# A change to a kernel

A Trainium2 kernel in raw Bass. Each change is traced through the code before it is run; then its result is given, and at the end why.

## The inputs

The reference program's inputs, by name, type and shape:

~~~text
x: float32 [64, 64, 128]
ctx_1024: float32 [64, 64, 128]
g_xattn: float32 [2]
g_ffn: float32 [2]
L0_xattn_Wq: float32 [128, 128]
L0_xattn_Wk: float32 [128, 128]
L0_xattn_Wv: float32 [128, 128]
L0_xattn_Wo: float32 [128, 128]
L0_ffn_ln1_w: float32 [2, 128]
L0_ffn_ln1_b: float32 [2, 128]
L0_ffn_ln2_w: float32 [2, 128]
L0_ffn_ln2_b: float32 [2, 128]
L0_ffn_wq: float32 [2, 128, 128]
L0_ffn_wk: float32 [2, 128, 128]
L0_ffn_wv: float32 [2, 128, 128]
L0_ffn_wo: float32 [2, 128, 128]
L0_ffn_bq: float32 [2, 128]
L0_ffn_bk: float32 [2, 128]
L0_ffn_bv: float32 [2, 128]
L0_ffn_bo: float32 [2, 128]
L0_ffn_gate_w: float32 [2, 128, 8]
L0_ffn_gate_b: float32 [2, 8]
L0_ffn_e_w1: float32 [2, 8, 128, 512]
L0_ffn_e_b1: float32 [2, 8, 512]
L0_ffn_e_w2: float32 [2, 8, 512, 128]
L0_ffn_e_b2: float32 [2, 8, 128]
L1_xattn_Wi_w: float32 [8, 384]
L1_xattn_Wi_b: float32 [8]
L1_xattn_Wf_w: float32 [8, 384]
L1_xattn_Wf_b: float32 [8]
L1_xattn_gn_w: float32 [128]
L1_xattn_gn_b: float32 [128]
L1_ffn_weight_int8: int8 [128, 128]
L1_ffn_weight_scale: float32 [128, 1]
L1_ffn_bias: float32 [128]
~~~

## The kernel

This version passes the check below. Parts that the changes do not touch are left out, as marked.

~~~python
from contextlib import ExitStack
import concourse.bass as bass
from concourse import mybir
P = 128
NSEQ, SEQ, D = 64, 64, 128
TOK = NSEQ * SEQ
NT = TOK // P
SPT = P // SEQ
HEADS, HD = 16, 8
MH, MHD = 8, 16
NE, DFF = 8, 512
CH = DFF // P
# ... lines 13 to 18 left out
VBUFS = 4
# ... lines 20 to 24 left out
XBUFS = 4
# ... lines 26 to 44 left out
def seen(eng, sem, value):
    if isinstance(value, int) and value <= 0:
        return
    eng.wait_ge(sem, value)
def capped(value, most):
    return min(value, most) if isinstance(value, int) else value
# ... lines 51 to 70 left out
def build(nc, A, out):
    with ExitStack() as ctx:
# ... lines 73 to 120 left out
        before = sb("before", [NSEQ, NSEQ])
# ... lines 122 to 144 left out
        vst = sb("vst", [P, VBUFS, SPT, HEADS // 2, 2, HD + 1])
# ... lines 146 to 148 left out
        work = sb("work", [P, 2 * CH * BLK])
# ... lines 150 to 156 left out
        ty = work[:, 7 * DFF:7 * DFF + XBUFS * D].rearrange("p (b n) -> p b n", b=XBUFS)
# ... lines 158 to 207 left out
        xg = sb("xg", [P, XBUFS, D])
        tb1s = sb("tb1s", [P, XBUFS, CH])
        tb2s = sb("tb2s", [P, XBUFS, D])
# ... lines 211 to 236 left out
        bn_done stat_link vare_ready std_ready rstd_ready xn_ready xt_ready xts_ready ctx_used
        scores_begun proj_ready k_ready qk_ready kbd_ready vbd_ready scores_ready max_ready shifted_ready probs_ready
        pt_ready pts_ready yt_ready yts_ready o_ready recip_ready y_ready outp_ready x_updated bias_added
        pre_tr pre_sb logits_ps logits_sb route_link route_exp mask_ready rank_ps slot_link onehots_ready inv_used rows_known xa_stored turn_tr turn_x turn_w1 turn_w2 turn_hid turn_gelu turn_out turn_y first_added xg0_loaded xg1_loaded xg2_loaded xg3_loaded y0_stored y1_stored y2_stored y3_stored in0_loaded in1_loaded in2_loaded in3_loaded hmean_ready seqlog_ready
        place_ps place_link tables_ready w1s_ready w2s_ready hs_ready quad_hid quad_gelu quad_out quad_added
# ... lines 242 to 247 left out
        S = {n: sem(n) for n in names.split()}
# ... lines 249 to 255 left out
        ATT = {"x": 0, 0: NT, 1: 2 * NT, "m": 3 * NT}
        TB = {"x": 0, 0: NT, 1: 2 * NT, "m": 3 * NT}
        UPD = {"x": 0, 0: NT, 1: 4 * NT, "m": 5 * NT}
# ... lines 259 to 311 left out
        def _(sp):
# ... lines 313 to 337 left out
            def turn_store(t, par, slot_):
                sp.wait_ge(S["turn_y"], t + 1)
                sp.dma_start(y_d[bass.ds(t * TURN, TURN), :], ty[:, slot_, :]).then_inc(y_stored[slot_], 16)
            pipeline(sp, [(0, turn_store, XBUFS)], NTURN)
            sp.wait_ge(S["x_updated"], UPD[0] + NT + 2 * NT)
# ... lines 343 to 354 left out
        def _(pool):
# ... lines 356 to 374 left out
            for half in range(2):
                for slot in range(VBUFS):
# ... lines 377 to 409 left out
                fresh(pool.memset(lower[:, :], 1.0))
                select(lower[:, :], [[1, P]], -1, -1)
                fresh(pool.iota(col_no[:, :], pattern=[[1, P]], base=0, channel_multiplier=0,
                                allow_small_or_imprecise_dtypes=True))
                fresh(pool.iota(turn_col[:, :], pattern=[[1, NTURN]], base=0, channel_multiplier=0,
                                allow_small_or_imprecise_dtypes=True))
                fresh(pool.iota(row_no[:, :], pattern=[[P, NT]], base=0, channel_multiplier=1,
                                allow_small_or_imprecise_dtypes=True))
                fresh(pool.iota(turn_no[:, :, :], pattern=[[1, NTURN], [0, NE]], base=0, channel_multiplier=0,
                                allow_small_or_imprecise_dtypes=True))
                fresh(pool.memset(sum_a[:, :, :], 0.0))
                fresh(pool.memset(sum_b[:, :, :], 0.0))
                fresh(pool.iota(iota8[:, :, :], pattern=[[0, NT], [1, NE]], base=0, channel_multiplier=0,
                                allow_small_or_imprecise_dtypes=True))
                fresh(pool.memset(before[:, :], 1.0))
                select(before[:, :], [[1, NSEQ]], -1, -1)
                fresh(pool.memset(ones_seq[:, :], 1.0))
                fresh(pool.iota(place_no[:, :], pattern=[[1, PLACES]], base=0, channel_multiplier=0,
                                allow_small_or_imprecise_dtypes=True))
                fresh(pool.iota(pair_no[:, :, :], pattern=[[1, NQUAD], [0, NE]], base=0, channel_multiplier=0,
                                allow_small_or_imprecise_dtypes=True))
                fresh(pool.iota(dump_col[:, :], pattern=[[0, NQUAD], [SEQ, QUAD]], base=TOK, channel_multiplier=0,
                                allow_small_or_imprecise_dtypes=True))
                fresh(pool.iota(col_off[:, :], pattern=[[0, NQUAD], [-SEQ, QUAD]], base=-TOK, channel_multiplier=SEQ,
                                allow_small_or_imprecise_dtypes=True))
                fresh(pool.memset(inner_all[:, TOK:TOK + QN], 0.0))
                fresh(pool.memset(h_all[:, TOK:TOK + QN], 0.0))
                fresh(pool.memset(upto_a[:, :], 0.0))
                fresh(pool.memset(upto_b[:, :], 0.0))
                CONSTS.append(n[0])
# ... lines 440 to 446 stand in the diff
                                               kmask[:, :, :], ALU.mult)
                    i.then_inc(S["kbd_ready"], 1)
                return fn
            def bias_step(l):
                def fn(t, par):
                    pool.wait_ge(S["xn_ready"], (SELF0, SELF1)[l] + t + 1)
                    pool.tensor_tensor(tile(inner, t), tile(inner, t), obias[:, l, :], ALU.add
                                       ).then_inc(S["bias_added"], 1)
                return fn
            def gather(t):
                seen(pool, S["turn_tr"], t + 1 - XBUFS)
                pool.indirect_dma_start(xg[:, t % XBUFS, :], None, x_d,
                                        bass.IndirectOffsetOnAxis(row_from[:, t:t + 1], 0)
                                        ).then_inc(xg_loaded[t % XBUFS], 16)
            def fetch(t):
                for c, dst in enumerate((y_first, y_second)):
                    pool.indirect_dma_start(tile(dst, t), None, y_d, bass.IndirectOffsetOnAxis(slot_of[:, c, t:t + 1], 0)
                                            ).then_inc(in_loaded[t // (NT // 4)], 16)
            pipeline(pool, [(2, kbd_step(ATT["x"]))])
            other_constants()
            pool.wait_ge(S["setup_copied"], 8)
            pipeline(pool, [(2, kbd_step(ATT[0])), (3, bias_step(0))])
            pool.wait_ge(S["rows_known"], 1)
            pool.wait_ge(S["xa_stored"], 16)
            for t in range(NTURN):
                gather(t)
            pool.wait_ge(S["turn_out"], NTURN)
            for b in range(XBUFS):
                pool.wait_ge(y_stored[b], 16 * len(range(b, NTURN, XBUFS)))
            for t in range(NT):
# ... lines 477 to 493 left out
            def store_xct(t, par):
                pool.wait_ge(S["xts_ready"], TB["m"] + t + 1)
# ... lines 496 to 502 left out
            def kbd16_step(t, par):
                seen(pool, S["scores_ready"], ATT["m"] + t - 1)
# ... lines 505 to 508 left out
                i.then_inc(S["kbd_ready"], 1)
            def vbd16_step(t, par):
                pool.wait_ge(dup_loaded[par], arrived(t, par, 32))
                seen(pool, S["o_ready"], ATT["m"] + t - 1)
# ... lines 513 to 527 left out
                               ).then_inc(S["xb_ready"], 1)
            pool.wait_ge(S["xn_ready"], NORM1 + NT)
            pool.tensor_tensor(x3, x3, rowb[:, R_B1:R_B1 + D].unsqueeze(1).to_broadcast([P, NT, D]), ALU.add
                               ).then_inc(S["xb_ready"], 1)
            pool.wait_ge(S["xb_ready"], 2)
            def finish(t, par):
                pool.wait_ge(S["o1_ready"], t + 1)
                seen(pool, out_stored[par], arrived(t, par, 16) - 16)
                pool.tensor_tensor(o3[:, par, :], o1[:, par, :], x_res[:, bass.ds(t * QW, QW)], ALU.add
                                   ).then_inc(S["o3_ready"], 1)
            pipeline(pool, [(0, finish)], NT // QT)
        @block.scalar
        def _(act):
            for dst, src in small_loads[N_WLOADS // 2:]:
                act.dma_start(dst, src).then_inc(S["weights_loaded"], 16)
            act.dma_start(b2b[:, :, :], A["L0_ffn_e_b2"][0:1, :, :].to_broadcast([P, NE, D])).then_inc(S["b2b_loaded"], 16)
            k = [0]
            def copied(dst, src):
                k[0] += 1
                act.wait_ge(S["setup_t"], k[0])
                nc.scalar.copy(dst, src).then_inc(S["setup_copied"], 1)
            copied(wx[:, :, :].rearrange("p a d -> p (a d)"), ps_s[:, 0:4 * D])
            copied(rowb[:, 512:532], ps_v[:, 0:20])
            act.wait_ge(S["setup_copied"], 2)
            nc.scalar.activation(tg[:, :], rowb[:, R_G:R_G + 4], ACT.Tanh).then_inc(S["setup_copied"], 1)
            def late_setup():
                copied(vec_t[:, :], ps_t[:, 0:78])
                copied(wg_t[:, :, :].rearrange("p a d -> p (a d)"), ps_o[:, 0:48])
                copied(rowb[:, 0:512], ps_a[:, 0:512])
                copied(w8t[:, :], ps_x[:, 0:P])
                copied(obias[:, :, :].rearrange("p l d -> p (l d)"), ps_t[:, 0:2 * D])
# ... lines 559 to 567 stand in the diff
                        i = nc.scalar.copy(xcts[:, par, :, :].rearrange("p a k -> p (a k)"), ps_x[:, 0:2 * P])
                    else:
                        i = nc.scalar.activation(xts[:, par, :], ps_x[:, 0:P], ACT.Identity,
                                                 bias=vec(vk + 1, l), scale=vec(vk, l))
                    i.then_inc(S["xts_ready"], 1)
                return fn
# ... lines 574 to 593 stand in the diff
                                           ps_a[h_, 2 * P:3 * P].rearrange("p (s j d) -> p s j d", s=SPT, d=HD))
                    i.then_inc(S["vbd_ready"], 1)
                return fn
# ... lines 597 to 616 stand in the diff
                pipeline(act, [(L_OUT, evac_yt(base)), (L_WEIGH, evac_pt(base)), (2, evac_qkv(base, l), VBUFS),
                               (1, evac_t(base, l, None if l is None else 0, l is None)),
                               (L_SCORES, exp_step(base))])
            def pre_affine(g):
                act.wait_ge(S["pre_tr"], g + 1)
                seen(act, S["logits_ps"], g - 1)
                nc.scalar.activation(hx[:, g % 2, :], (ps_x, ps_a)[g % 2][:, :], ACT.Identity, bias=vec(3, 0),
                                     scale=vec(2, 0)).then_inc(S["pre_sb"], 1)
            def seq_affine(g):
                act.wait_ge(S["pre_tr"], NB + g + 1)
                nc.scalar.activation(h_t[:, g * BLK:(g + 1) * BLK], (ps_x, ps_a)[g % 2][:, :], ACT.Identity,
# ... lines 628 to 639 stand in the diff
                i.then_inc(S["turn_gelu"], 1)
            def row_std(k):
                act.wait_ge(S["vare_ready"], k + 1)
                nc.scalar.activation(std[:, :], vare[:, :], ACT.Sqrt).then_inc(S["std_ready"], 1)
            row_std(0)
            act.wait_ge(S["pool_const"], CONSTS[1])
            attention("x", None)
            row_std(1)
            late_setup()
            def route_exp(l, nr, nt):
                act.wait_ge(S["route_link"], ROUTE_AT(l, ROUTE_EXP))
                nc.scalar.activation(e21[0:nr, 0:nt], e21[0:nr, 0:nt], ACT.Exp).then_inc(S["route_exp"], 1)
            row_std(2)
            attention(0, 0)
            row_std(3)
            for g in range(NB):
                pre_affine(g)
            route_exp(0, P, NT)
            pipeline(act, [(1, turn_affine), (2, turn_gelu, XBUFS)], NTURN)
            row_std(4)
            attention(1, 1)
            row_std(5)
            for g in range(NB):
                seq_affine(g)
            route_exp(1, NSEQ, 1)
            def first_weights(t, par):
                seen(act, S["quad_hid"], t - 1)
                e = act.value_load(expert_of[0:1, bass.ds(t, 1)], min_val=0, max_val=NE - 1)
                nc.scalar.copy(w1s[:, par, :].unsqueeze(1), w1[:, bass.ds(e, 1), :])
                seen(act, S["quad_gelu"], t - 1)
                nc.scalar.copy(b1s[:, par, :], vec_t[:, bass.ds(e * CH + (14 + NE * CH), CH)]
                               ).then_inc(S["w1s_ready"], 1)
            def quad_gelu(t, par):
# ... lines 673 to 677 left out
                i.then_inc(S["quad_gelu"], 1)
            act.wait_ge(S["ffn_w_loaded"], 16 * 4)
            act.wait_ge(S["tables_ready"], 1)
            pipeline(act, [(2, quad_gelu), (0, first_weights)], NQUAD, 2)
# ... lines 682 to 687 left out
            def query_copy(t, par):
                if isinstance(t, int) and t == 0:
                    act.wait_ge(S["xct_stored"], NT)
                seen(act, S["scores_ready"], ATT["m"] + t - 1)
# ... lines 692 to 700 left out
            def evac_ctil(t, par):
                act.wait_ge(S["pt_ready"], ATT["m"] + t + 1)
                seen(act, S["o_ready"], ATT["m"] + t - 1)
                nc.scalar.copy(probs_t[:, par, 0:512], (ps_a, ps_x)[par][:, :]).then_inc(S["pts_ready"], 1)
            def store_o(t, par):
                act.wait_ge(S["o_ready"], ATT["m"] + t + 1)
# ... lines 707 to 726 left out
                nc.scalar.activation(q8[:, par, :], qb[:, par, :], ACT.Identity, bias=magic[:, :]
                                     ).then_inc(S["q8_ready"], 1)
            def evac_q8(t, par):
                act.wait_ge(S["q8t_ps"], t + 1)
                seen(act, S["acc8_ready"], t - 1)
                nc.scalar.copy(q8t[:, par, :], q8ps[par]).then_inc(S["q8t_ready"], 1)
            pipeline(act, [(3, evac_q8), (1, unshift)], NT // QT)
        @block.tensor
        def _(pe):
            pe.wait_ge(S["pool_const"], CONSTS[0])
            pe.wait_ge(S["weights_loaded"], 16 * N_WLOADS)
            def mm(o, a, b, start=True, stop=True):
                return nc.tensor.matmul(o, a, b, start=start, stop=stop, skip_group_check=True)
            for k in range(4):
                i = nc.tensor.transpose(ps_s[:, k * D:(k + 1) * D], wraw[:, k, :], ident[:, :])
            i.then_inc(S["setup_t"], 1)
            mm(ps_v[:, 0:20], ones_row[:, :], rows[:, 512:532]).then_inc(S["setup_t"], 1)
            pe.wait_ge(S["setup_copied"], 2)
            def late_setup():
                nc.tensor.transpose(ps_t[:, 0:78], vecs[:, :], ident[0:78, 0:78]).then_inc(S["setup_t"], 1)
                for k in range(3):
                    i = nc.tensor.transpose(ps_o[:, k * 16:(k + 1) * 16], wg_raw[:, k, :], ident[0:16, 0:16])
                i.then_inc(S["setup_t"], 1)
                mm(ps_a[:, 0:512], ones_row[:, :], rows[:, 0:512]).then_inc(S["setup_t"], 1)
                pe.wait_ge(S["dve_setup"], 1)
                nc.tensor.transpose(ps_x[:, 0:P], w8f[:, :], ident[:, :]).then_inc(S["setup_t"], 1)
                pe.wait_ge(S["setup_copied"], 4)
                for l in range(LAYERS):
                    mm(ps_t[:, l * D:(l + 1) * D], vec(6, l).to_broadcast([P, P]), wself[:, l, 3, :], True, False)
                    i = mm(ps_t[:, l * D:(l + 1) * D], ones_row[:, :], rows[:, R_BO + l * D:R_BO + (l + 1) * D], False, True)
                i.then_inc(S["setup_t"], 1)
# ... lines 758 to 778 stand in the diff
                    wv = w(2).rearrange("p (j g d) -> p g j d", g=2, d=HD)
                    for s in range(SPT):
                        for g in range(2):
                            at = 2 * P + s * SEQ
                            i = mm(ps_a[64 * g:64 * g + 64, at:at + SEQ].rearrange("p (j d) -> p j d", d=HD),
                                   src[:, s * SEQ:(s + 1) * SEQ], wv[:, g, :, :])
                    i.then_inc(S["proj_ready"], 1)
# ... lines 786 to 792 stand in the diff
                    for s in range(SPT if masked else 0):
                        for r in range(2):
                            h_ = slice(64 * r, 64 * r + 64)
                            mm(ps_s3[64 * s:64 * s + 64, r, :], identb[h_, h_],
                               causal[h_, :, :].rearrange("p a b -> p (a b)"), True, False)
                    for s in range(SPT):
                        for r in range(2):
                            h_ = slice(64 * r, 64 * r + 64)
                            i = mm(ps_s3[64 * s:64 * s + 64, r, :], qts[h_, par, s * SEQ:(s + 1) * SEQ],
                                   km[h_, par, s, :, :].rearrange("p h k -> p (h k)"), not masked, True)
                    i.then_inc(S["scores_ready"], 1)
                return fn
# ... lines 805 to 811 stand in the diff
                return fn
# ... lines 813 to 820 stand in the diff
                                   probs_t[:, par, j * P + s * SEQ:j * P + (s + 1) * SEQ],
                                   vst[:, slot, s, j, :, :].rearrange("p g d -> p (g d)"))
                    i.then_inc(S["o_ready"], 1)
                return fn
# ... lines 825 to 831 stand in the diff
                def fn(t, par):
                    pe.wait_ge(S["yts_ready"], ATT[base] + t + 1)
                    mm(ps_v[:, 0:D], yts[:, par, :], wx[:, 3, :] if l is None else wself[:, l, 3, :]
                       ).then_inc(S["outp_ready"], 1)
                return fn
            def attention(base, l, nbase):
                early = [] if l is not None else [(1, ctx_transpose(base))]
                pipeline(pe, [(L_SCORES, scores(base, l is not None)),
                              (L_OUT, transpose_y(base)), (L_WEIGH, transpose_probs(base)),
                              (2, project(base, l))]
                             + early + [(1, transposes(base, nbase)), (L_OUT, out_project(base, l)),
                                        (L_WEIGH, weigh(base), VBUFS)])
            def pre_transpose(g):
                pe.wait_ge(S["xn_ready"], PRE0 + (g + 1) * SUB)
                seen(pe, S["pre_sb"], g - 1)
                for q in range(SUB):
                    i = nc.tensor.transpose((ps_x, ps_a)[g % 2][:, q * P:(q + 1) * P], tile(h_t, g * SUB + q), ident[:, :])
                i.then_inc(S["pre_tr"], 1)
            def seq_transpose(g):
                pe.wait_ge(S["xn_ready"], PRE1 + (g + 1) * SUB)
                seen(pe, S["pre_sb"], NB + g - 1)
                for q in range(SUB):
                    i = nc.tensor.transpose((ps_x, ps_a)[g % 2][:, q * P:(q + 1) * P], xw[:, g % 2, q * P:(q + 1) * P],
                                            ident[:, :])
                i.then_inc(S["pre_tr"], 1)
            def pre_logits(g):
                pe.wait_ge(S["pre_sb"], g + 1)
                for q in range(SUB):
                    t = g * SUB + q
                    i = mm(ps_o[:, t * NE:(t + 1) * NE], hx[:, g % 2, q * P:(q + 1) * P], gatew[:, 0, :])
                i.then_inc(S["logits_ps"], 1)
            def ranks():
                pe.wait_ge(S["mask_ready"], 1)
                m = chosen_b[:, :, :].rearrange("p t e -> p (t e)")
                mm(ps_a[:, 0:NT * NE], lower[:, :], m)
                mm(ps_x[:, 0:NT * NE], ones_b[:, :], m).then_inc(S["rank_ps"], 1)
            def invert(k):
                pe.wait_ge(S["onehots_ready"], k + 1)
                for j in range(COLS):
                    i = mm(ps_v[:, 0:NTURN], onehot_b[:, k % 4, j, :], onehot_a[:, k % 2, j, :],
                           k == 0 and j == 0, k == PIECES - 1 and j == COLS - 1)
# ... lines 873 to 891 stand in the diff
                i.then_inc(S["turn_out"], 1)
            attention("x", None, CROSS)
            late_setup()
            attention(0, 0, SELF0)
            for g in range(NB + 1):
                if g < NB:
                    pre_transpose(g)
                if g:
                    pre_logits(g - 1)
            ranks()
            for k in range(PIECES):
                invert(k)
            pipeline(pe, [(1, turn_transpose, XBUFS), (3, turn_second, XBUFS), (1, turn_hidden)], NTURN)
            attention(1, 1, SELF1)
            for g in range(NB):
                seq_transpose(g)
            pe.wait_ge(S["hmean_ready"], NB)
            mm(ps_a[0:NSEQ, 0:NE], hmean[:, :], gatew[:, 1, :]).then_inc(S["seqlog_ready"], 1)
            pe.wait_ge(S["route_link"], ROUTE_AT(1, ROUTE_COUNTS))
            mm(ps_a[0:NSEQ, 0:NE], before[:, :], counts[:, :])
            mm(ps_a[:, NE:2 * NE], ones_seq[:, :], counts[:, :]).then_inc(S["place_ps"], 1)
            pe.wait_ge(S["route_link"], ROUTE_AT(1, ROUTE_LINKS[1]))
            nc.tensor.transpose(ps_o[0:NE, 0:NSEQ], cw[0:NSEQ, 0, :], ident[0:NSEQ, 0:NSEQ]
                                ).then_inc(S["place_ps"], 1)
            pe.wait_ge(S["place_link"], 1)
            mm(ps_x[:, 2 * PLACES:2 * PLACES + NSEQ], b2w[:, :], cw_t[:, :]).then_inc(S["place_ps"], 1)
            pe.wait_ge(S["place_link"], PLACE_TABLES)
            for v in range(2):
                for k in range(2):
                    i = mm(ps_x[:, v * PLACES:(v + 1) * PLACES], ones_seq[:, :], at_place[:, v, k, :],
                           k == 0, k == 1)
            i.then_inc(S["place_ps"], 1)
# ... lines 924 to 930 stand in the diff
            def quad_second(t, par):
                pe.wait_ge(S["quad_gelu"], t + 1)
                pe.wait_ge(S["w2s_ready"], t + 1)
                seen(pe, S["quad_added"], t - 1)
                for c in range(CH):
                    i = mm((ps_o, ps_v)[par][:, 0:QN], w2s[:, par, c * D:(c + 1) * D], gels[:, par, c * QN:(c + 1) * QN],
                           c == 0, c == CH - 1)
                i.then_inc(S["quad_out"], 1)
            pe.wait_ge(S["tables_ready"], 1)
            pipeline(pe, [(3, quad_second), (1, quad_hidden)], NQUAD, 2)
            pe.wait_ge(S["quad_added"], NQUAD)
            for b in range(NB):
                seen(pe, S["rows_added"], b - 1)
                for k in range(SUB):
                    c = (b * SUB + k) * P
                    i = nc.tensor.transpose(ps_s3[:, b % 2, k * P:(k + 1) * P], inner[:, c:c + P], ident[:, :])
                i.then_inc(S["rows_ps"], 1)
            def gates_step(t, par):
                pe.wait_ge(S["xts_ready"], TB["m"] + t + 1)
                seen(pe, S["gates_sb"], t)
                for k, a in enumerate((xts, cts, cts)):
                    mm(ps_a[:, 0:16], a[:, par, :], wg_t[:, k, :], k == 0, False)
                mm(ps_a[:, 0:16], ones_row[:, :], rows[:, R_GI:R_GI + 16], False, True).then_inc(S["gates_ps"], 1)
            pipeline(pe, [(2, gates_step), (1, ctx_transpose("m")), (1, transposes("m", MLSTM))])
            pe.wait_ge(S["gate_link"], 2)
            mm(ps_v[:, 0:NT * MH], block_tri[:, :], lsig[:, :, :].rearrange("p t h -> p (t h)")
               ).then_inc(S["csum_ps"], 1)
            pe.wait_ge(S["avec_ready"], 1)
            def decay_step(t, par):
                pe.wait_ge(S["adiag_ready"], t + 1)
# ... lines 961 to 965 left out
            def scores16(t, par):
                pe.wait_ge(S["qcopy_ready"], t + 1)
                pe.wait_ge(S["kbd_ready"], ATT["m"] + t + 1)
# ... lines 969 to 972 left out
                i.then_inc(S["scores_ready"], 1)
            def transpose_ctil(t, par):
                pe.wait_ge(S["ctil_ready"], t + 1)
                seen(pe, S["pts_ready"], ATT["m"] + t - 1)
# ... lines 977 to 979 left out
                i.then_inc(S["pt_ready"], 1)
            def weigh16(t, par):
                pe.wait_ge(S["pts_ready"], ATT["m"] + t + 1)
# ... lines 983 to 989 left out
                i.then_inc(S["o_ready"], 1)
# ... lines 991 to 1007 left out
            pe.wait_ge(S["fin_link"], 4)
            pipeline(pe, [(4, q8_product), (2, q8_transpose)], NT // QT)
        @block.vector
        def _(dve):
            V = nc.vector
            dve.wait_ge(S["x_loaded"], 16)
            def sums_step(src, need=None, base=0):
                def sums(t, par):
                    if need:
                        dve.wait_ge(S[need], base + t + 1)
                    V.bn_stats(stats[:, bass.ds(t, 1), :].rearrange("p a s -> p (a s)"), tile(src, t)
                               ).then_inc(S["bn_done"], 1)
                return sums
            def row_stats(k):
                n = [STAT_LINKS * k]
                def link(i):
                    n[0] += 1
                    i.then_inc(S["stat_link"], 1)
                    dve.wait_ge(S["stat_link"], n[0])
                dve.wait_ge(S["bn_done"], NT * (k + 1))
                even, odd = stats[:, :, 1], stats[:, :, 4]
                link(V.tensor_tensor(half_gap[:, :], even, odd, ALU.subtract))
                link(V.tensor_tensor(mean[:, :], even, odd, ALU.add))
                link(V.tensor_scalar(mean[:, :], mean[:, :], 0.5, None, ALU.mult))
                link(V.scalar_tensor_tensor(half_gap[:, :], half_gap[:, :], 0.25, half_gap[:, :], ALU.mult, ALU.mult))
                link(V.tensor_tensor(var[:, :], stats[:, :, 2], stats[:, :, 5], ALU.add))
                link(V.scalar_tensor_tensor(var[:, :], var[:, :], 1.0 / D, half_gap[:, :], ALU.mult, ALU.add))
                V.tensor_scalar(vare[:, :], var[:, :], EPS, None, ALU.add).then_inc(S["vare_ready"], 1)
                assert n[0] == STAT_LINKS * (k + 1)
                dve.wait_ge(S["std_ready"], k + 1)
                V.reciprocal(rstd[:, :], std[:, :]).then_inc(S["rstd_ready"], 1)
# ... lines 1039 to 1045 stand in the diff
            def shift_step(base):
                def fn(t, par):
                    dve.wait_ge(S["scores_ready"], ATT[base] + t + 1)
# ... lines 1049 to 1055 stand in the diff
                return fn
# ... lines 1057 to 1063 stand in the diff
                    V.tensor_tensor(y[:, par, :].rearrange("p (h d) -> p h d", h=HEADS), o3_[:, :, 0:HD],
                                    recip[:, par, :].unsqueeze(2).to_broadcast([P, HEADS, HD]), ALU.mult
                                    ).then_inc(S["y_ready"], 1)
                return fn
            def add_step(base, dst, scale):
                def fn(t, par):
                    dve.wait_ge(S["outp_ready"], ATT[base] + t + 1)
                    if base != "x":
                        dve.wait_ge(S["bias_added"], base * NT + t + 1)
                    V.scalar_tensor_tensor(tile(dst, t), ps_v[:, 0:D], scale, tile(dst, t), ALU.mult, ALU.add
                                           ).then_inc(S["x_updated"], 1)
                return fn
            def attention(base, src, nbase, scale):
                row_stats(nbase // NT)
                pipeline(dve, [(L_OUT, y_step(base)), (1, norm_step(src, nbase, base)),
                               (L_SCORES, shift_step(base)), (L_OUT + 1, sums_step(src, "x_updated", UPD[base])),
                               (L_OUT, add_step(base, src, scale))])
            def plain_norm(src, dst, base, sums_too):
                def fn(t, par):
                    V.tensor_scalar(tile(dst, t), tile(src, t), mean[:, bass.ds(t, 1)], rstd[:, bass.ds(t, 1)],
                                    ALU.subtract, ALU.mult).then_inc(S["xn_ready"], 1)
                row_stats(base // NT)
                if sums_too:
                    pipeline(dve, [(0, fn), (1, sums_step(dst, "xn_ready", base))], unroll=8)
                else:
                    pipeline(dve, [(0, fn)], unroll=8)
                dve.wait_ge(S["xn_ready"], base + NT)
            def best_two(rows_, n, l):
                k = [ROUTE_AT(l, 0)]
                def link(i):
                    k[0] += 1
# ... lines 1095 to 1146 left out
            def find_slots():
# ... lines 1148 to 1160 left out
                link(V.tensor_scalar(tiles_of[:, :], tiles_of[:, :], MAGIC, None, ALU.add))
                link(V.tensor_scalar(upto_a[:, NE:2 * NE], tiles_of[:, :], MAGIC, None, ALU.subtract))
                for src, dst, d in ((upto_a, upto_b, 1), (upto_b, upto_a, 2), (upto_a, upto_b, 4)):
                    link(V.tensor_tensor(dst[:, NE:2 * NE], src[:, NE:2 * NE], src[:, NE - d:2 * NE - d], ALU.add))
                pos, hot = cand[:, :, :], (cw, oneh)
                link(V.tensor_tensor(pos, ps_a[:, 0:NT * NE].rearrange("p (t e) -> p t e", e=NE),
                                     sum_b[:, pad - 1:pad + NT - 1, :], ALU.add))
                link(V.scalar_tensor_tensor(pos, upto_b[:, NE - 1:2 * NE - 1].unsqueeze(1).to_broadcast([P, NT, NE]),
                                            float(TURN), pos, ALU.mult, ALU.add))
                for c in range(2):
                    link(V.tensor_tensor(hot[c][:, :, :], hot[c][:, :, :], pos, ALU.mult))
                    link(V.tensor_reduce(slot[:, c, :], hot[c][:, :, :], AXX, ALU.add))
                link(V.tensor_scalar(slot_half[:, :, :], slot[:, :, :], 1.0 / P, 0.5 / P - 0.5, ALU.mult, ALU.add))
                link(V.tensor_scalar(slot_half[:, :, :], slot_half[:, :, :], MAGIC, None, ALU.add))
                link(V.tensor_scalar(slot_half[:, :, :], slot_half[:, :, :], MAGIC, None, ALU.subtract))
                link(V.scalar_tensor_tensor(slot_row[:, :, :], slot_half[:, :, :], -float(P), slot[:, :, :],
                                            ALU.mult, ALU.add))
                for n in range(PIECES):
                    c, t0 = divmod(n * COLS, NT)
                    seen(dve, S["inv_used"], n - 1)
                    V.tensor_tensor(onehot_b[:, n % 4, :, :], col_no[:, :].unsqueeze(1).to_broadcast([P, COLS, P]),
                                    slot_row[:, c, t0:t0 + COLS].unsqueeze(2).to_broadcast([P, COLS, P]), ALU.is_equal)
                    for j in range(COLS):
                        i = V.tensor_scalar(onehot_a[:, n % 2, j, :], turn_col[:, :], slot_half[:, c, t0 + j:t0 + j + 1],
                                            row_no[:, t0 + j:t0 + j + 1], ALU.is_equal, ALU.mult)
                    i.then_inc(S["onehots_ready"], 1)
                link(V.tensor_tensor(past0[:, :, :], turn_no[:, :, :],
                                     upto_b[0:1, NE:2 * NE].unsqueeze(1).to_broadcast([1, NTURN, NE]), ALU.is_ge))
                link(V.tensor_reduce(turn_f[:, :], past0[:, :, 0:NE - 1], AXX, ALU.add))
                link(V.tensor_copy(turn_of[:, :], turn_f[:, :]))
                dve.wait_ge(S["inv_used"], PIECES)
# ... lines 1192 to 1199 stand in the diff
                V.tensor_copy(tb2s[:, slot_, :].unsqueeze(1), b2b[:, bass.ds(e, 1), :])
                V.tensor_copy(tw1s[:, par, :].unsqueeze(1), w1[:, bass.ds(e, 1), :]).then_inc(S["turn_w1"], 1)
                V.tensor_copy(tw2s[:, slot_, :].unsqueeze(1), w2[:, bass.ds(e, 1), :, :].rearrange("p e c d -> p e (c d)")
                              ).then_inc(S["turn_w2"], 1)
            def turn_bias(t, par, slot_):
                dve.wait_ge(S["turn_out"], t + 1)
                seen(dve, y_stored[slot_], (t - slot_) * (16 // XBUFS))
                V.tensor_tensor(ty[:, slot_, :], (ps_o, ps_v)[par][:, 0:D], tb2s[:, slot_, :], ALU.add
                                ).then_inc(S["turn_y"], 1)
            def combine(t):
                V.scalar_tensor_tensor(tile(inner, t), tile(y_first, t), tw1[:, t:t + 1], tile(inner, t),
                                       ALU.mult, ALU.add).then_inc(S["x_updated"], 1)
            def combine_second(t):
                dve.wait_ge(S["x_updated"], UPD[0] + NT + 2 * (t // 4 * 4) + min(4, NT - t // 4 * 4) + t % 4)
                V.scalar_tensor_tensor(tile(inner, t), tile(y_second, t), tw2[:, t:t + 1], tile(inner, t),
                                       ALU.mult, ALU.add).then_inc(S["x_updated"], 1)
            pipeline(dve, [(0, sums_step(x_res))], unroll=8)
            dve.wait_ge(S["weights_loaded"], 16 * N_WLOADS)
            V.tensor_copy(w8f[:, :], w8[:, :].bitcast(I8)).then_inc(S["dve_setup"], 1)
            dve.wait_ge(S["setup_copied"], 3)
            V.tensor_scalar(coef[:, 0:1], tg[:, 0:1], ROW0_PAIRS, None, ALU.mult).then_inc(S["dve_setup"], 1)
            dve.wait_ge(S["dve_setup"], 2)
            attention("x", x_res, CROSS, coef[:, 0:1])
            plain_norm(x_res, inner, NORM0, True)
            attention(0, inner, SELF0, 1.0)
            dve.wait_ge(S["x_updated"], UPD[0] + NT)
            row_stats(PRE0 // NT)
            for g in range(NB):
                pre_norm(g)
            dve.wait_ge(S["setup_copied"], 8)
            dve.wait_ge(S["pool_const"], CONSTS[2])
# ... lines 1231 to 1241 left out
            pipeline(dve, [(3, turn_bias, XBUFS), (0, turn_weights, XBUFS)], NTURN)
            for q in range(0, NT, 4):
# ... lines 1244 to 1248 left out
                for t in range(q, q + 4):
                    dve.wait_ge(S["x_updated"], UPD[0] + NT + 2 * q + 4 + t - q + 1)
                    sums_step(inner)(t, 0)
            attention(1, inner, SELF1, 1.0)
            dve.wait_ge(S["x_updated"], UPD[1] + NT)
# ... lines 1254 to 1347 left out
            def ctil_step(t, par):
                dve.wait_ge(S["d_ready"], t + 1)
                dve.wait_ge(S["scores_ready"], ATT["m"] + t + 1)
                seen(dve, S["pt_ready"], ATT["m"] + t - 1)
# ... lines 1352 to 1355 left out
            def head_norms():
# ... lines 1357 to 1391 left out
                V.tensor_tensor(x3, x3, yt, ALU.add).then_inc(S["x_updated"], 1)
            head_norms()
            dve.wait_ge(S["x_updated"], UPD["m"] + 1)
# ... lines 1395 to 1447 left out
~~~

## The check

Each version is built for the chip and then run in the instruction-level simulator with its race detector on. The run must end, and the outputs must be finite and agree with the reference within bounds. A version can fail by a data race, a semaphore race, a deadlock, NaN or inf, wrong values, a read of memory that it has not written, or a refusal by the build. The simulator fills memory that was never written with NaN and refuses most reads of bytes that still belong to an earlier tile.

## Change 1, to the kernel above

~~~diff
--- before.py
+++ after.py
@@ -440,7 +440,6 @@
             def kbd_step(base):
                 def fn(t, par):
                     pool.wait_ge(S["qk_ready"], base + t + 1)
-                    seen(pool, S["scores_ready"], base + t - 1)
                     for g in range(SPT):
                         i = pool.tensor_tensor(km[:, par, g, :, :],
                                                kts[:, par, g:g + 1, :].to_broadcast([P, 8, SEQ]),
@@ -559,9 +558,7 @@
             def evac_t(base, l, vk, both):
                 def fn(t, par):
                     act.wait_ge(S["xt_ready"], TB[base] + t + 1)
-                    if base in ("x", 0, 1):
-                        seen(act, S["proj_ready"], ATT[base] + t - 1)
-                    else:
+                    if base == "m":
                         seen(act, S["gates_ps"], t - 1)
                         seen(act, S["xct_stored"], t - 1)
                     if vk is None:
@@ -574,20 +571,18 @@
             def evac_qkv(base, l):
                 def fn(t, par, slot):
                     act.wait_ge(S["proj_ready"], ATT[base] + t + 1)
-                    seen(act, S["kbd_ready"], ATT[base] + t - 1)
+                    seen(act, S["scores_ready"], ATT[base] + t - 1)
                     dst = kts[:, par, :, :].rearrange("p s k -> p (s k)")
                     if l is None:
                         nc.scalar.copy(dst, ps_a[:, P:2 * P]).then_inc(S["k_ready"], 1)
                     else:
                         nc.scalar.activation(dst, ps_a[:, P:2 * P], ACT.Identity, bias=vec(5, l)
                                              ).then_inc(S["k_ready"], 1)
-                    seen(act, S["scores_ready"], ATT[base] + t - 1)
                     if l is None:
                         nc.scalar.copy(qts[:, par, :], ps_a[:, 0:P]).then_inc(S["qk_ready"], 1)
                     else:
                         nc.scalar.activation(qts[:, par, :], ps_a[:, 0:P], ACT.Identity, bias=vec(4, l)
                                              ).then_inc(S["qk_ready"], 1)
-                    seen(act, S["o_ready"], ATT[base] + t + 1 - VBUFS)
                     for g in range(2):
                         h_ = slice(64 * g, 64 * g + 64)
                         i = nc.scalar.copy(vst[h_, slot, :, :, g, 0:HD],
@@ -597,20 +592,17 @@
             def exp_step(base):
                 def fn(t, par):
                     act.wait_ge(S["shifted_ready"], ATT[base] + t + 1)
-                    seen(act, S["pt_ready"], ATT[base] + t - 1)
                     nc.scalar.activation(probs[:, par, :], shifted[:, par, :], ACT.Exp, scale=HD ** -0.5
                                          ).then_inc(S["probs_ready"], 1)
                 return fn
             def evac_pt(base):
                 def fn(t, par):
                     act.wait_ge(S["pt_ready"], ATT[base] + t + 1)
-                    seen(act, S["o_ready"], ATT[base] + t - 1)
                     nc.scalar.copy(probs_t[:, par, :], ps_t[:, :]).then_inc(S["pts_ready"], 1)
                 return fn
             def evac_yt(base):
                 def fn(t, par):
                     act.wait_ge(S["yt_ready"], ATT[base] + t + 1)
-                    seen(act, S["outp_ready"], ATT[base] + t - 1)
                     nc.scalar.copy(yts[:, par, :], ps_v[:, P:2 * P]).then_inc(S["yts_ready"], 1)
                 return fn
             def attention(base, l):
@@ -628,12 +620,10 @@
                                      bias=vec(3, 1), scale=vec(2, 1)).then_inc(S["pre_sb"], 1)
             def turn_affine(t, par):
                 act.wait_ge(S["turn_tr"], t + 1)
-                seen(act, S["turn_hid"], t - 1)
                 nc.scalar.activation(txs[:, par, :], (ps_x, ps_a)[par][:, 0:TURN], ACT.Identity, bias=vec(3, 0),
                                      scale=vec(2, 0)).then_inc(S["turn_x"], 1)
             def turn_gelu(t, par, slot_):
                 act.wait_ge(S["turn_hid"], t + 1)
-                seen(act, S["turn_out"], t - 1)
                 for c in range(CH):
                     i = nc.scalar.activation(gels[:, par, c * TURN:(c + 1) * TURN], (ps_s, ps_t)[par][:, c * TURN:(c + 1) * TURN],
                                              ACT.Gelu, bias=tb1s[:, slot_, c:c + 1])
@@ -758,21 +748,18 @@
                 pe.wait_ge(S["setup_copied"], 8)
             def ctx_transpose(base):
                 def fn(t, par):
-                    seen(pe, S["xts_ready"], TB[base] + t)
                     pe.wait_ge(ctx_loaded[par], (8 * NT if base == "m" else 0) + arrived(t, par, 16))
                     nc.tensor.transpose(ps_x[:, P:2 * P], ctx_in[:, par, :], ident[:, :]).then_inc(S["ctx_used"], 1)
                 return fn
             def transposes(base, nbase):
                 def fn(t, par):
                     pe.wait_ge(S["xn_ready"], nbase + t + 1)
-                    seen(pe, S["xts_ready"], TB[base] + t)
                     nc.tensor.transpose(ps_x[:, 0:P], xn[:, par, :], ident[:, :]).then_inc(S["xt_ready"], 1)
                 return fn
             def project(base, l):
                 w = (lambda k: wx[:, k, :]) if l is None else (lambda k: wself[:, l, k, :])
                 def fn(t, par):
                     pe.wait_ge(S["xts_ready"], TB[base] + t + 1)
-                    seen(pe, S["vbd_ready"], ATT[base] + t)
                     src = xts[:, par, :] if l is not None else cts[:, par, :]
                     mm(ps_a[:, P:2 * P], w(1), src)
                     mm(ps_a[:, 0:P], w(0), xts[:, par, :])
@@ -786,7 +773,6 @@
                 return fn
             def scores(base, masked):
                 def fn(t, par):
-                    pe.wait_ge(S["qk_ready"], ATT[base] + t + 1)
                     pe.wait_ge(S["kbd_ready"], ATT[base] + t + 1)
                     seen(pe, S["shifted_ready"], ATT[base] + t)
                     pe.sem_inc(S["scores_begun"], 1)
@@ -805,7 +791,6 @@
             def transpose_probs(base):
                 def fn(t, par):
                     pe.wait_ge(S["probs_ready"], ATT[base] + t + 1)
-                    seen(pe, S["pts_ready"], ATT[base] + t)
                     for j in range(HEADS // 2):
                         i = nc.tensor.transpose(ps_t[:, j * P:(j + 1) * P], probs[:, par, j * P:(j + 1) * P], ident[:, :])
                     i.then_inc(S["pt_ready"], 1)
@@ -813,8 +798,6 @@
             def weigh(base):
                 def fn(t, par, slot):
                     pe.wait_ge(S["pts_ready"], ATT[base] + t + 1)
-                    pe.wait_ge(S["vbd_ready"], ATT[base] + t + 1)
-                    seen(pe, S["y_ready"], ATT[base] + t)
                     for j in range(HEADS // 2):
                         for s in range(SPT):
                             i = mm(ps_o[64 * s:64 * s + 64, j * 2 * (HD + 1):(j + 1) * 2 * (HD + 1)],
@@ -825,7 +808,6 @@
             def transpose_y(base):
                 def fn(t, par):
                     pe.wait_ge(S["y_ready"], ATT[base] + t + 1)
-                    seen(pe, S["x_updated"], UPD[base] + t)
                     nc.tensor.transpose(ps_v[:, P:2 * P], y[:, par, :], ident[:, :]).then_inc(S["yt_ready"], 1)
                 return fn
             def out_project(base, l):
@@ -873,19 +855,18 @@
                 i.then_inc(S["inv_used"], 1)
             def turn_transpose(t, par, slot_):
                 pe.wait_ge(xg_loaded[slot_], (t - slot_) * (16 // XBUFS) + 16)
-                seen(pe, S["turn_x"], t - 1)
                 nc.tensor.transpose((ps_x, ps_a)[par][:, 0:P], xg[:, slot_, :], ident[:, :]).then_inc(S["turn_tr"], 1)
             def turn_hidden(t, par):
                 pe.wait_ge(S["turn_x"], t + 1)
                 pe.wait_ge(S["turn_w1"], t + 1)
-                seen(pe, S["turn_gelu"], t - 1)
                 for c in range(CH):
                     i = mm((ps_s, ps_t)[par][:, c * TURN:(c + 1) * TURN], tw1s[:, par, c * P:(c + 1) * P], txs[:, par, :])
                 i.then_inc(S["turn_hid"], 1)
             def turn_second(t, par, slot_):
                 pe.wait_ge(S["turn_gelu"], t + 1)
-                pe.wait_ge(S["turn_w2"], t + 1)
-                seen(pe, S["turn_y"], t - 1)
+                if isinstance(t, int):
+                    pe.wait_ge(S["turn_w2"], t + 1)
+                    seen(pe, S["turn_y"], t - 1)
                 for c in range(CH):
                     i = mm((ps_o, ps_v)[par][:, 0:D], gels[:, par, c * TURN:(c + 1) * TURN],
                            tw2s[:, slot_, c * D:(c + 1) * D], c == 0, c == CH - 1)
@@ -924,7 +905,6 @@
             def quad_hidden(t, par):
                 pe.wait_ge(S["hs_ready"], t + 1)
                 pe.wait_ge(S["w1s_ready"], t + 1)
-                seen(pe, S["quad_gelu"], t - 1)
                 for c in range(CH):
                     i = mm((ps_s, ps_t)[par][:, c * QN:(c + 1) * QN], w1s[:, par, c * P:(c + 1) * P], hs[:, par, :])
                 i.then_inc(S["quad_hid"], 1)
@@ -1039,7 +1019,8 @@
                 dve.wait_ge(S["rstd_ready"], k + 1)
             def norm_step(src, base, tb):
                 def fn(t, par):
-                    seen(dve, S["xt_ready"], TB[tb] + t - 1)
+                    if tb == "m" or isinstance(t, int):
+                        seen(dve, S["xt_ready"], TB[tb] + t - 1)
                     V.tensor_scalar(xn[:, par, :], tile(src, t), mean[:, bass.ds(t, 1)], rstd[:, bass.ds(t, 1)],
                                     ALU.subtract, ALU.mult).then_inc(S["xn_ready"], 1)
                 return fn
@@ -1049,7 +1030,6 @@
                     s3 = ps_s[:, :].rearrange("p (h k) -> p h k", k=SEQ)
                     V.tensor_reduce(rowmax[:, par, :], s3, AXX, ALU.max).then_inc(S["max_ready"], 1)
                     dve.wait_ge(S["max_ready"], ATT[base] + t + 1)
-                    seen(dve, S["probs_ready"], ATT[base] + t - 1)
                     V.tensor_tensor(shifted[:, par, :].rearrange("p (h k) -> p h k", k=SEQ), s3,
                                     rowmax[:, par, :].unsqueeze(2).to_broadcast([P, HEADS, SEQ]), ALU.subtract
                                     ).then_inc(S["shifted_ready"], 1)
@@ -1057,7 +1037,6 @@
             def y_step(base):
                 def fn(t, par):
                     dve.wait_ge(S["o_ready"], ATT[base] + t + 1)
-                    seen(dve, S["yt_ready"], ATT[base] + t - 1)
                     o3_ = ps_o[:, 0:HEADS * (HD + 1)].rearrange("p (h d) -> p h d", h=HEADS)
                     V.reciprocal(recip[:, par, :].unsqueeze(2), o3_[:, :, HD:HD + 1]).then_inc(S["recip_ready"], 1)
                     dve.wait_ge(S["recip_ready"], ATT[base] + t + 1)
@@ -1192,8 +1171,8 @@
                 V.tensor_copy(row_from[:, :], ps_v[:, 0:NTURN])
                 V.tensor_copy(slot_of[:, :, :], slot[:, :, :]).then_inc(S["rows_known"], 1)
             def turn_weights(t, par, slot_):
-                seen(dve, S["turn_hid"], t - 1)
-                seen(dve, S["turn_out"], t + 1 - XBUFS)
+                if isinstance(t, int):
+                    seen(dve, S["turn_hid"], t - 1)
                 seen(dve, S["turn_y"], t + 1 - XBUFS)
                 e = dve.value_load(turn_of[0:1, bass.ds(t, 1)], min_val=0, max_val=NE - 1)
                 V.tensor_copy(tb1s[:, slot_, :], vec_t[:, bass.ds(e * CH + 14, CH)])
~~~

### Trace

1. Inventory.
- `kbd_step`: drops a `scores_ready` wait (`km`).
- `evac_t`: drops `proj_ready` (`xts`); the "m" branch stays.
- `evac_qkv`: `kbd_ready` becomes `scores_ready` ahead of the `kts` copy; the later `scores_ready` and `o_ready` go (`qts`, `vst`).
- `exp_step`, `evac_pt`, `evac_yt`: drop `pt_ready`, `o_ready`, `outp_ready` (`probs`, `probs_t`, `yts`).
- `turn_affine`, `turn_gelu`: drop `turn_hid`, `turn_out` (`txs`, `gels`).
- `ctx_transpose`, `transposes`: drop `xts_ready` (`ps_x`). `project`: drops `vbd_ready` (`ps_a`). `scores`: drops `qk_ready`.
- `transpose_probs`, `weigh`, `transpose_y`: drop `pts_ready`; `vbd_ready` and `y_ready`; `x_updated` (`ps_t`, `vst`, `ps_o`, `ps_v`).
- `turn_transpose`, `turn_hidden`, `quad_hidden`: drop `turn_x`, `turn_gelu`, `quad_gelu`. `turn_second`: two waits only for integer t.
- `norm_step`: `xt_ready` only for integer t or "m". `shift_step`, `y_step`: drop `probs_ready`, `yt_ready`. `turn_weights`: `turn_out` goes, `turn_hid` only for integer t.

2. Ground for transitive arguments. The Trainium skill, "TensorE: Matmul & The Clock Gate", states that MATMULs complete in program order, so a later PE increment covers earlier PE reads and writes. It also calls ACT and DVE strict FIFO. The kernel itself relies on later increments there: `V.tensor_copy(row_from[:, :], ...)` has no increment, and only the following `slot_of` copy raises `rows_known`. The body of `pipeline` and the values of L_SCORES, L_WEIGH, L_OUT (LS, LW, LO) are left out; the lists are read as step s running fn(s - offset) in list order.

3. `kbd_step`. Can km[par] be overwritten while scores(t-2) reads it? Pool waits `qk_ready` t+1, raised after ACT's new `scores_ready` t-1 in `evac_qkv`. For t=2 this is value 1, meaning scores(0) is done.

4. `evac_t`. xts[par] at t was read by project(t-2). PE runs project(t-1) and then transposes(t) in step t+1, so `xt_ready` t+1 covers project(t-2). For "m" the branch is the same as before.

5. `evac_qkv`. kts[par] was read by kbd(t-2); scores(t-2) waited `kbd_ready` t-1, so `scores_ready` t-1 covers both kts and qts. The new wait merely comes earlier in the same ACT routine, and `k_ready` feeds no printed waiter on the way to scores(t-2); no cycle arises. Can `vst` lose its protection? VBUFS=4, so weigh(t-4) must be finished. `proj_ready` t+1 comes from project(t) in PE step t+2, after weigh(t+1-LW) of the step before; this covers t-4 when LW ≤ 5. ACT also runs evac_yt(t+2-LO) first, whose `yt_ready` follows `o_ready`; LO ≤ 6 suffices. With stages one step apart (3, 4, 5) both hold. Across bases, project(0) follows every weigh of the former base.

6. `exp_step`: probs[par] was read by transpose_probs(t-2). ACT runs evac_pt(t+LS-LW), which waits `pt_ready`, earlier in the same step; a gap LW-LS of 1 or 2 is enough. `evac_pt`: transpose_probs(t) follows weigh(t-1) on PE, hence weigh(t-2). `evac_yt`: transpose_y(t) follows out_project(t-1). These close on PE order.

7. `transposes` and `ctx_transpose`. Could ps_x be overwritten before evac_t(t-1) reads it? In step t+1, project(t-1) first waits `xts_ready` TB+t, exactly the dropped value; both transposes come after it in the list. At t=1, project(0) waits TB+1. For "m", gates_step(t-1) has the same wait and is listed first. At t=0 of base 0, project(NT-1) of "x" waited NT.

8. `project`. ps_a is read by evac_qkv(t-1), whose V copies are last. ACT step t+1 runs evac_qkv(t-1) and then evac_t(t). project(t) waits `xts_ready` t+1, so the V copies precede it in ACT's FIFO. With t=1: evac_qkv(0), then evac_t(1), then project(1).

9. `scores`: `kbd_ready` t+1 implies `qk_ready` t+1 through Pool's own wait. `transpose_probs`: weigh(t-1), one PE step earlier, waits `pts_ready` ATT+t. At base 1, ps_t was last used by turn_hidden, and turn_second waited for `turn_gelu`.

10. `weigh`. `pts_ready` t+1 follows exp(t) and evac_pt(t) on ACT, both after evac_qkv(t) in step t+2, so `vst` is written. For ps_o, y_step(t-1) must have read it: transpose_y(t-1) waits `y_ready` t in PE step t-1+LO, and weigh(t) is last in step t+LW. The order needs LO ≤ LW+1. LO must exceed LW because transpose_y precedes weigh in a step; LO = LW+1 is the natural value, but its line is left out.

11. `transpose_y`, the likeliest bank conflict: PE writes ps_v while DVE's add_step(t-1) reads columns 0:D of that bank. The Trainium skill, "PSUM — Partial Sum Buffer", says disjoint columns of one bank and quadrant still collide. DVE step t-1+LO ends with add_step(t-1), and y_step(t) opens the next step. `y_ready` t+1 therefore follows the add in the FIFO, and y_step(t) waits for its own reciprocal in between. ACT's evac_yt(t-1) is covered by out_project(t-1) waiting `yts_ready` t. out_project(t) is after transpose_y(t), so columns 0:D are free as well. At base 1, turn_bias reads of ps_v precede y_step(0) on DVE.

12. `turn_*` on PE: list transpose(s-1), second(s-3), hidden(s-1). transpose(t) follows hidden(t-2), which waited `turn_x` t-1. hidden(t) in step t+1 follows second(t-2), which waited `turn_gelu` t-1. turn_affine(t) on `turn_tr` t+1 follows hidden(t-2); turn_gelu(t) on `turn_hid` t+1 follows second(t-2). quad_hidden(t) likewise follows quad_second(t-2).

13. `turn_second` with a register t. Is tw2s written? `turn_w1` t+1 alone does not cover the later tw2s copy. But step t+2 ran hidden(t+1), which waited `turn_w1` t+2; that copy follows tw2s(t) on DVE. Also weights(t+1) follows turn_bias(t-2) in DVE order, which covers `turn_y` t-1. Only the tail lacks hidden(t+1), for example t = NTURN-1, and integer t keeps both waits there.

14. `turn_weights`. Kept `turn_y` t-3 means turn_bias(t-4) ran, which waited `turn_out` t-3; this covers tw2s and, through `turn_gelu`, tb1s. For tw1s with register t, turn_bias(t-3) waited `turn_out` t-2; second(t-3) sits in PE step t, after hidden(t-2) in step t-1. At t=2 no bias has run, and the integer branch waits `turn_hid` 1.

15. `norm_step` with register t: shift(t-LS) in DVE step t waited for scores(t-LS) of PE step t, after transposes(t-2) of step t-1. The prologue keeps its wait. `shift_step`: scores(t) follows transpose_probs(t+LS-1-LW), which waited `probs_ready`; with gap 1 this is t-2, the tile needed. `y_step`: add_step(t-1) waited `outp_ready` t, after transpose_y(t-1). All three buffers stay guarded.

16. Weighing. Each removed wait traced here is restated by an earlier wait on the same engine or by a kept wait upstream; the retained integer branches match the pipeline ends where that cover is missing. No new operand or name appears. The riskiest access is weigh(t) into ps_o, covered by `pe.wait_ge(S["y_ready"], ATT[base] + t + 1)` in transpose_y, given one-step stage distances. The residual risk is those unprinted constants and the unprinted pipeline body. The version is expected to pass.

Verdict before the run: it passes the check (chance of passing: 86 in 100).

### Result

The version passed the check. It also gave the right result on a Trainium2 chip.

## Why change 1 passed

A near version failed with a data race:

~~~text
RaceCondition: Single-core race (core 0)
READ(work) without proper synchronization with prior op WRITE(work) which is DVE instruction #1080, but this READ is only synchronized with DVE instructions through #1079.
Prior Instruction I-8323 : DVE TensorCopy out=[dt.float32@work_set+2048:[[4096, 128], [1, 512]]] in=[dt.float32@w12_set:R[DVE_tmp_8328][[8192, 128], [1, 512]]]  update:S[turn_w2]++1
Current Instruction I-5149 :  PE Matmult wait:S[turn_gelu]>=71 out=[dt.float32@ps_o_set:[[512, 128], [1, 128]]] in=[dt.float32@work_set+2048:[[4096, 128], [1, 128]], dt.float32@probs_t_set:[[2048, 128], [1, 128]]] start_tensor_calc=True stop_tensor_calc=False tile_size=(128, 128) tile_position=(0, 0) 
~~~

From that version to this one:

~~~diff
--- before.py
+++ after.py
@@ -865,4 +865,7 @@
             def turn_second(t, par, slot_):
                 pe.wait_ge(S["turn_gelu"], t + 1)
+                if isinstance(t, int):
+                    pe.wait_ge(S["turn_w2"], t + 1)
+                    seen(pe, S["turn_y"], t - 1)
                 for c in range(CH):
                     i = mm((ps_o, ps_v)[par][:, 0:D], gels[:, par, c * TURN:(c + 1) * TURN],
~~~

The weakest point is `turn_second`, where `pe.wait_ge(S["turn_w2"], t + 1)` and the `turn_y` wait now stand only under `isinstance(t, int)`.

The code decides the middle trips. By the lists, `turn_hidden(t+1)` runs in PE step t+2 and waits `turn_w1` t+2. `turn_second(t)` runs in step t+3. DVE makes the `tw2s` copy of t before the `tw1s` copy of t+1, so the former wait covers the write.

The last trip has no `turn_hidden(t+1)`. Its own `turn_w1` t+1 stops at the `tw1s` copy, one instruction before the `tw2s` copy. The near run shows this: the matmul waits `turn_gelu>=71`, so t = 70, and is synchronised through DVE #1079. The racing write is #1080, which increments `turn_w2`. That t = 70 is the last trip is likely; `NTURN` is not printed.

The integer branch closes this pair. Its other line, `seen(pe, S["turn_y"], t - 1)`, is needed there too: `turn_w1` 71 reaches only `turn_bias(67)`, while `turn_second(70)` overwrites the bank that `turn_bias(68)` reads. Dropping that line alone is not run.

In `turn_weights`, register trips are covered by `turn_bias(t-3)`, which waited `turn_out` t-2; PE runs `turn_second(t-3)` after `turn_hidden(t-2)`.

The trace in hindsight. The forecast was right. Step 13 decided it: it placed the gap at "t = NTURN-1" and closed it with the two integer waits; the near run met the `turn_w2` half.

Steps 5, 6, 10 and 15 rest on stage constants left out of the print; step 15's `shift_step` argument needs a gap of at most 1 between the score and weigh stages. Step 13 also takes from the unprinted `pipeline` body that the tail gets integer t. The pass is consistent with these readings and leaves no race in the simulated run, but does not show the constants themselves.

To carry over. When waits in a software pipeline are dropped because an earlier stage's call for the next trip implies them, check the last trip separately: no next trip exists there, and its own wait may stop one instruction short of the needed write.
